# A change to a kernel

A Trainium2 kernel in raw Bass. Each change is traced through the code before it is run; then its result is given, and at the end why.

## The inputs

From the reference program:

~~~python
kernel_name = 'mk_gnn_preln_d4_gnn_r16_9e0f8b'
~~~

The reference program's inputs, by name, type and shape:

~~~text
x: float32 [6250, 96]
src: int32 [100000]
dst: int32 [100000]
L0_gnn_qW: float32 [96, 96]
L0_gnn_kW: float32 [96, 96]
L0_gnn_vW: float32 [96, 96]
L1_gnn_W: float32 [96, 96]
L1_gnn_b: float32 [96]
L3_gnn_W1: float32 [96, 96]
L3_gnn_b1: float32 [96]
L3_gnn_W2: float32 [96, 96]
L3_gnn_b2: float32 [96]
~~~

## The kernel

This version passes the check below. Parts that the changes do not touch are left out, as marked.

~~~python
from contextlib import ExitStack, contextmanager
import concourse.bass as bass
from concourse import mybir
ALU = mybir.AluOpType
ACT = mybir.ActivationFunctionType
AX = mybir.AxisListType
F32, F16, BF16, F8 = mybir.dt.float32, mybir.dt.float16, mybir.dt.bfloat16, mybir.dt.float8e4
I32, U8 = mybir.dt.int32, mybir.dt.uint8
P = 128
NODES, EDGES, D, HEADS = 6250, 100000, 96, 4
DH = D // HEADS
TILES = -(-NODES // P)
LAST = NODES - (TILES - 1) * P
GROUP = 2 * P
GROUPS = -(-NODES // GROUP)
WIDE = GROUPS * GROUP
PAIRS = (TILES + 1) // 2
BTILES = 2 * PAIRS
RUN = 36
CAP = P * RUN
SCAN = 125
COLS = EDGES // SCAN
CHUNK = 5
CHUNKS = GROUPS // CHUNK
AV = D + HEADS + 1
RING = 7
# ... lines 27 to 31 left out
EPS_LN, EPS_ATT, EPS_MSG = 1e-5, 1e-8, 1e-7
STEPS, ALPHA, BETA = 10, 0.1, 0.9
THETA = BETA ** STEPS + ALPHA * sum(BETA ** i for i in range(STEPS))
class Sig:
    def __init__(self, ctx, nc, name):
        self.sem = ctx.enter_context(nc.semaphore(name))
        self.count = 0
        self.frames = []
    def now(self, more=0):
        value = self.count + more
        for i, per in self.frames:
            if per:
                value = i * per + value
        return self, value
    def by(self, ins, n=1):
        ins.then_inc(self.sem, n)
        self.count += n
        return self.now()
def wait(eng, *tokens):
    for sig, value in tokens:
        if not isinstance(value, int) or value > 0:
            eng.wait_ge(sig.sem, value)
def settle(eng, spare):
    eng.sem_inc(spare.sem, 1)
class Net:
    def __init__(self, nc, ctx):
        self.nc = nc
        self.v, self.a, self.pe, self.pool, self.sp = nc.vector, nc.scalar, nc.tensor, nc.gpsimd, nc.sync
        self.sigs = []
        def sig(name):
            self.sigs.append((name, Sig(ctx, nc, name)))
            return self.sigs[-1][1]
        self.sv, self.sa, self.se, self.sg = sig("sv"), sig("sa"), sig("se"), sig("sg")
# ... lines 65 to 77 stand in the diff
    def buf(self, ctx, name, shape, dt):
        return ctx.enter_context(self.nc.sbuf_tensor(name, shape, dt))
    def bank(self, ctx, name, dt=F32):
        return ctx.enter_context(self.nc.psum_tensor(name, [P, 2048 // mybir.dt.size(dt)], dt))
    def V(self, ins):
        return self.sv.by(ins)
    def A(self, ins):
        return self.sa.by(ins)
    def E(self, ins):
        return self.se.by(ins)
    def G(self, ins):
        return self.sg.by(ins)
    def meet(self, *engines):
        own = [(self.v, self.sv), (self.a, self.sa), (self.pe, self.se), (self.pool, self.sg)]
        for e in engines:
            for _, s in own:
                wait(e, s.now())
    @contextmanager
    def loop(self, trips, **per):
        start = {n: s.count for n, s in self.sigs}
        if self.se.frames:
            for e in (self.v, self.a, self.pe, self.pool, self.sp):
                settle(e, self.spare)
        with self.nc.Fori(0, trips) as i:
            for n, s in self.sigs:
                s.frames.append((i, per.get(n, 0)))
            yield i
        found = {n: s.count - start[n] for n, s in self.sigs if s.count != start[n]}
        if found != per:
            raise ValueError(f"increments in one pass: {found}")
        for n, s in self.sigs:
            s.frames.pop()
            s.count = start[n] + trips * per.get(n, 0)
def over(ap, n):
    return ap.unsqueeze(2).to_broadcast([ap.shape[0], ap.shape[1], n])
def under(ap, n):
    return ap.unsqueeze(1).to_broadcast([ap.shape[0], n, ap.shape[1]])
def layernorm_relu(n, s):
    v, a = n.v, n.a
    m, var, rstd = s.col
    n.meet(v, a)
    t = n.V(v.tensor_reduce(m[:], s.X[:], AX.X, ALU.add))
    wait(v, t)
    t = n.V(v.tensor_scalar(m[:], m[:], 1.0 / D, None, ALU.mult))
    wait(v, t)
    t = n.V(v.tensor_tensor(s.H[:], s.X[:], over(m[:], D), ALU.subtract))
    wait(a, t)
    t = n.A(a.square(s.T, s.H[:]))
    wait(v, t)
    t = n.V(v.tensor_reduce(var[:], s.T, AX.X, ALU.add))
    wait(v, t)
    t = n.V(v.tensor_scalar(var[:], var[:], 1.0 / D, EPS_LN, ALU.mult, ALU.add))
    t = inv_sqrt(n, rstd, var, t)
    wait(v, t)
    return n.V(v.scalar_tensor_tensor(s.H[:], s.H[:], 0.0, over(rstd[:], D), ALU.max, ALU.mult))
def inv_sqrt(n, y, x, t):
    wait(n.a, t)
    t = n.A(n.a.sqrt(y[:], x[:]))
    wait(n.v, t)
    return n.V(n.v.reciprocal(y[:], y[:]))
def linear(n, s, name, src, w, cols, bias, finish, **per):
    a, pe, nc = n.a, n.pe, n.nc
    rows_in = D + 1 if bias else D
    n.meet(n.v, a, pe, n.pool)
    with ExitStack() as ctx:
        tr = [n.bank(ctx, f"{name}_tr{i}") for i in range(2)]
        mm = [n.bank(ctx, f"{name}_mm{i}") for i in range(4)]
        with n.loop(BODIES, **per) as i:
            n.meet(n.v, a, pe)
# ... lines 147 to 165 left out
def bucket_edges(n, s, src_in, dst_in):
    v, a, pe, pool, sp, nc = n.v, n.a, n.pe, n.pool, n.sp, n.nc
    with ExitStack() as ctx:
# ... lines 169 to 172 left out
        first = n.buf(ctx, "first", [1, GROUPS], I32)
# ... lines 174 to 182 left out
        bt = n.buf(ctx, "bt", [P, TILES, RUN], BF16)
# ... lines 184 to 191 left out
        sp.dma_start(dall[:], dst_in.rearrange("(p e) -> p e", p=SCAN)).then_inc(n.ld.sem, 16)
        n.ld.count += 16
        wait(v, n.ld.now())
        for g in range(GROUPS):
            t = n.V(v.tensor_scalar(junk[:], dall[:], float(g * GROUP), None, ALU.is_lt, ALU.add,
                                    accum_out=below[:, g:g + 1]))
# ... lines 198 to 203 left out
        t = n.V(v.tensor_copy(first[:], first_f[:]))
        wait(sp, t)
        for g in range(GROUPS):
            at = sp.value_load(first[0:1, g:g + 1], min_val=0, max_val=EDGES - CAP)
            for buf_, arr in ((es, src_in), (ed, dst_in)):
                sp.dma_start(buf_[:, g, :], arr[bass.ds(at, CAP)].rearrange("(p r) -> p r", p=P)).then_inc(n.ld.sem, 16)
        n.ld.count += 32 * GROUPS
        t = n.G(pool.iota(base[:], [[GROUP, GROUPS]], base=0, channel_multiplier=0,
# ... lines 212 to 216 left out
        wait(v, n.ld.now())
        t = n.V(v.tensor_tensor(dloc[:], ed[:], over(base[:], RUN), ALU.subtract))
        wait(v, t)
        t = n.V(v.tensor_scalar(valid[:], dloc[:], float(GROUP - 1), None, ALU.is_le))
        wait(v, t)
        t = n.V(v.scalar_tensor_tensor(valid[:], dloc[:], 0.0, valid[:], ALU.is_ge, ALU.mult))
        wait(v, t)
        n.V(v.tensor_scalar(dloc[:], dloc[:], 1.0, None, ALU.add))
        t = n.V(v.tensor_scalar(ti[:], es[:], P - 1, None, ALU.bitwise_and))
        wait(v, t)
        t = n.V(v.tensor_scalar(sloc[:], ti[:], 1.0, None, ALU.add))
# ... lines 228 to 230 left out
        t = n.V(v.scalar_tensor_tensor(tile1[:], ti[:], 1.0, valid[:], ALU.add, ALU.mult))
        number = s.count1[:, 0:TILES]
        flat = "p k r -> p (k r)"
        with n.loop(GROUPS, sv=5 + RUN, sg=2, se=1 + RUN, sa=1) as g:
            n.meet(v, a, pe, pool)
            t_b = n.V(v.tensor_tensor(bt[:], over(number, RUN), under(tile1[:, g, :], TILES), ALU.is_equal))
            wait(v, t_b)
            wait(pool, t_b)
            for i, val in enumerate((sloc, dloc)):
                t_vals = n.G(pool.tensor_tensor(vals[:, :, i, :], bt[:].rearrange("p k r -> p r k"),
                                                over(val[:, g, :], TILES), ALU.mult))
            t = n.V(v.tensor_tensor_scan(seen[:].rearrange(flat), keep[:].rearrange(flat), bt[:].rearrange(flat), 0.0,
                                         ALU.mult, ALU.add))
            wait(pe, t)
            t = n.E(pe.matmul(pp[:, 0:TILES], s.tri[:], seen[:, :, RUN - 1], start=True, stop=True))
            wait(v, t)
            t = n.V(v.tensor_tensor(prod[:], seen[:], over(pp[:, 0:TILES], RUN), ALU.add))
            wait(v, t)
            t = n.V(v.tensor_tensor(prod[:], prod[:], bt[:], ALU.mult))
            wait(v, t)
            t = n.V(v.tensor_reduce(rank[:], prod[:].rearrange("p k r -> p r k"), AX.X, ALU.add))
            wait(v, t)
            for r in range(RUN):
                t = n.V(v.tensor_scalar(onerank[:, r, :], s.count1[:, 0:P], rank[:, r:r + 1], None, ALU.is_equal))
                if r == 0:
                    wait(pe, t_vals)
                wait(pe, t)
                te = n.E(pe.matmul(po[:, 0:2 * TILES], onerank[:, r, :], vals[:, r, :, :].rearrange("p i k -> p (i k)"),
                                   start=r == 0, stop=r == RUN - 1))
            wait(a, te)
            n.A(a.activation(s.slots[:, :, 0:TILES, g],
                             po[:, 0:2 * TILES].rearrange("p (i k) -> p i k", i=2), ACT.Copy))
        n.meet(v, a, pe, pool)
        t = n.V(v.tensor_scalar(base[:], base[:], -1.0, None, ALU.add))
        wait(v, t)
        n.V(v.scalar_tensor_tensor(s.idx[:], s.slots[:, 1, :, :], 1.0,
                                   under(base[:], BTILES), ALU.max, ALU.add))
        t = n.V(v.tensor_scalar(s.slotmax[:], s.slots[:, 0, :, :].rearrange("p k g -> p (k g)"), 0.5, None,
                                ALU.is_gt, ALU.add, accum_out=s.full[:]))
        wait(pe, t)
        t = n.E(pe.matmul(pc[0:1, 0:1], s.ones[:, 0:1], s.full[:], start=True, stop=True))
# ... lines 272 to 471 stand in the diff
    if not panels:
        wait(sp, n.done.now())
    def body(i):
        used0, free0, done0 = n.used.now(), n.free.now(), n.done.now()
        for r in range(RING):
            if panels or r == RING - 1:
                wait(sp, (n.done, done0[1] + (r + 1) - RING))
            else:
                wait(sp, (n.used, used0[1] + (r + 1) - (RING - 1)))
            settle(sp, n.spare)
            slot = s.ring[:, r, :]
            if panels:
                src = mat[RING * i + r, :, 0:PANEL]
                n.ring[r].by(sp.dma_start(slot, src), 16)
            else:
                src = mat[r * RING:(r + 1) * RING, :, bass.ds(i * (RING * P), RING * P)].rearrange("t p e -> p t e")
                n.ring[r].by(sp.dma_start(slot.rearrange("p (t e) -> p t e", t=RING), src), 16)
        w8 = s.ring[:].bitcast(F8)
        if panels:
            for r in range(RING):
                wait(pe, n.ring[r].now(), (n.free, free0[1] + (r + 1) - RING))
                settle(pe, n.spare)
                w = w8[:, r, :].rearrange("p (k e) -> p k e", e=P)
                for k in range(TILES):
                    t = pe.matmul(ps[r][:, 0:cols], w[:, k, :], U[:, k, 0:cols], start=k == 0, stop=k == TILES - 1)
                t = n.done.by(t)
                finish(i, r, ps[r], t)
        else:
            ends = []
            for r in range(RING):
                wait(pe, n.ring[r].now())
                settle(pe, n.spare)
                w = w8[:, r, :].rearrange("p (t j e) -> p t j e", t=RING, j=RING)
                for q in range(RING):
                    for j in range(RING):
                        if r == 0 and q == 0:
                            wait(pe, (n.free, free0[1] + (j + 1) - RING))
                            settle(pe, n.spare)
                        t = pe.matmul(ps[j][:, 0:cols], w[:, q, j, :], U[:, r * RING + q, 0:cols],
                                      start=r == q == 0, stop=r == q == RING - 1)
                        if r == q == RING - 1:
                            ends.append(n.done.by(t))
                if r < RING - 1:
                    n.used.by(t)
# ... lines 516 to 518 left out
def split16(n, src, U, at, t):
    v, a = n.v, n.a
    hi = U[:, :, at:at + D]
    wait(a, t)
    t = n.A(a.activation(hi, src, ACT.Copy))
# ... lines 524 to 526 left out
    return n.A(a.activation(U[:, :, at + D:at + 2 * D], src, ACT.Copy, scale=LO))
def softmax_dense(n, s, ps):
    v, a = n.v, n.a
    t_h = layernorm_relu(n, s)
    with ExitStack() as ctx:
# ... lines 532 to 539 left out
        t = n.A(a.activation(s.T, s.H[:], ACT.Exp))
# ... lines 541 to 565 left out
        with n.loop(BODIES, used=RING - 1, free=RING, done=RING, sv=7 * RING, sa=RING,
                    **{f"ring{r}": 16 for r in range(RING)}) as i:
# ... lines 568 to 593 left out
def appnp_dense(n, s, ps):
# ... lines 595 to 597 left out
    with ExitStack() as ctx:
# ... lines 599 to 625 left out
        per = dict(free=RING, done=RING, sv=2 * RING, sa=4 * RING,
# ... lines 627 to 673 left out
        with n.loop(BODIES, sv=2 * RING, sa=RING, **ring_per) as i:
# ... lines 675 to 689 left out
        for part in range(3):
# ... lines 691 to 710 left out
        with n.loop(BODIES, sv=3 * RING, sa=RING, **ring_per) as i:
# ... lines 712 to 733 left out
def split_q_keep_kv(n, s, kvall, qf):
    def finish(i, j, p_, t):
        tile = bass.ds(RING * i + j, 1)
        v, a = n.v, n.a
        wait(v, t, n.sv.now())
# ... lines 739 to 741 left out
        for part in range(3):
# ... lines 743 to 750 left out
def gnn(nc, x_in, src_in, dst_in, qw, kw, vw, w1, b1, w31, b31, w32, b32, out):
    with ExitStack() as top:
        n = Net(nc, top)
        v, a, pe, pool, sp = n.v, n.a, n.pe, n.pool, n.sp
        s = Store()
        s.kv_d = nc.dram_tensor("kv_rows", [NODES, 2 * D], F32).ap()
        s.c_d = nc.dram_tensor("adjacency", [BTILES, P, WIDE], U8).ap()
        s.t_d = nc.dram_tensor("adjacency_t", [BTILES, P, WIDE], U8).ap()
        s.X = n.buf(top, "X", [P, TILES, D], F32)
        s.H = n.buf(top, "H", [P, TILES, D], F32)
        s.R = n.buf(top, "T", [P, BTILES, D], F32)
        s.T = s.R[:, 0:TILES, :]
        s.ident = n.buf(top, "ident", [P, P], F32)
        s.identb = n.buf(top, "identb", [P, P], BF16)
        s.count1 = n.buf(top, "count1", [P, GROUP], BF16)
        s.tri = n.buf(top, "tri", [P, P], BF16)
        s.ones = n.buf(top, "ones", [P, P], F32)
        s.odeg = n.buf(top, "odeg", [P, BTILES], F32)
        s.ideg = n.buf(top, "ideg", [P, TILES], F32)
        s.most = n.buf(top, "most_all", [P, 1], F32)
        s.full = n.buf(top, "full", [P, 1], F32)
        fits = n.buf(top, "fits", [1, 1], I32)
        s.filled = n.buf(top, "filled", [1, 1], F32)
        s.col = [n.buf(top, f"col{i}", [P, TILES], F32) for i in range(3)]
# ... lines 775 to 778 left out
        t = n.V(v.memset(s.X[:, TILES - 1, :], 0.0))
        for i, w in enumerate((qw, kw, vw)):
            sp.dma_start(wq[:, i * D:(i + 1) * D], w).then_inc(n.ld.sem, 16)
        for b_, w, bias in zip(wl, (w1, w31, w32), (b1, b31, b32)):
            sp.dma_start(b_[0:D, :], w).then_inc(n.ld.sem, 16)
            sp.dma_start(b_[D:D + 1, :], bias.rearrange("(a n) -> a n", a=1)).then_inc(n.ld.sem, 16)
        sp.dma_start(s.X[:, 0:TILES - 1, :],
                     x_in[0:NODES - LAST, :].rearrange("(k p) f -> p k f", p=P)).then_inc(n.ld.sem, 16)
        wait(sp, t)
        sp.dma_start(s.X[0:LAST, TILES - 1, :], x_in[NODES - LAST:NODES, :]).then_inc(n.ld.sem, 16)
        n.ld.count += 16 * 11
        t_loaded = n.ld.now()
        n.G(pool.memset(s.ones[:], 1.0))
        n.G(pool.memset(s.ident[:], 0.0))
        t = n.G(pool.iota(s.count1[:], [[1, GROUP]], base=1, channel_multiplier=0,
                          allow_small_or_imprecise_dtypes=True))
        wait(pool, t)
        n.G(pool.affine_select(out=s.ident[:], in_=s.ident[:], compare_op=ALU.not_equal, fill=1.0, base=0,
                               pattern=[[-1, P]], channel_multiplier=1))
        t_const = n.G(pool.affine_select(out=s.tri[:], in_=s.ones[:], compare_op=ALU.is_gt, fill=0.0, base=0,
                                         pattern=[[1, P]], channel_multiplier=-1))
        wait(v, t_const, t_loaded)
        n.V(v.tensor_copy(s.identb[:], s.ident[:]))
        n.V(v.memset(s.aT[D:D + 1, :], 1.0))
        wait(pe, t_const, t_loaded)
        wait(a, t_loaded)
        layernorm_relu(n, s)
        with ExitStack() as ctx:
            s.q3 = n.buf(ctx, "q3", [P, BTILES, 3, D], BF16)
            s.slots = n.buf(ctx, "slots", [P, 2, BTILES, GROUPS], F32)
            s.idx = n.buf(ctx, "idx", [P, BTILES, GROUPS], I32)
            s.slotmax = n.buf(ctx, "slotmax", [P, BTILES * GROUPS], BF16)
            n.V(v.memset(s.q3[:, TILES:BTILES, :, :], 0.0))
            n.V(v.memset(s.slots[:, :, TILES:BTILES, :], 0.0))
            with ExitStack() as c2:
                kvall = n.buf(c2, "kvall", [P, TILES, 2 * D], F32)
                qf = n.buf(c2, "qf", [P, D], F32)
                linear(n, s, "qkv", s.H, wq, 3 * D, False, split_q_keep_kv(n, s, kvall, qf),
                       sv=7 * RING, sa=3, se=2 * RING)
                wait(sp, n.sv.now())
                sp.dma_start(s.kv_d[0:NODES - LAST, :].rearrange("(k p) f -> p k f", p=P),
                             kvall[:, 0:TILES - 1, :]).then_inc(n.ld.sem, 16)
                sp.dma_start(s.kv_d[NODES - LAST:NODES, :], kvall[0:LAST, TILES - 1, :]).then_inc(n.ld.sem, 16)
                n.ld.count += 32
# ... lines 823 to 829 stand in the diff
            wait(pe, n.sv.now())
            t = n.E(pe.matmul(pf[0:1, 0:P], s.most[:], s.ident[:], start=True, stop=True))
            wait(v, t)
            t = n.V(v.tensor_reduce(high[:], pf[0:1, 0:P], AX.X, ALU.max))
            wait(v, t)
            t = n.V(v.tensor_scalar(high[:], high[:], EXACT, None, ALU.is_le))
            wait(v, t)
            t = n.V(v.tensor_scalar(s.filled[:], s.filled[:], float(EDGES), None, ALU.is_equal))
            wait(v, t)
            t = n.V(v.tensor_tensor(fits[:], s.filled[:], high[:], ALU.mult))
            for e in (v, a, pe, pool, sp):
                wait(e, t)
            dense = nc.values_load(fits[0:1, 0:1], min_val=0, max_val=1)
            n.meet(v, a, pe, pool, sp)
        before = [sig.count for _, sig in n.sigs]
        with nc.If(dense > 0):
            dense_layers(n, s, wl, out)
        for (_, sig), count in zip(n.sigs, before):
            sig.count = count
        with nc.Else():
            edge_layers(n, s, wq, wl, src_in, dst_in, out)
def add_attention(n, s):
    t = n.V(n.v.tensor_tensor(s.X[:], s.X[:], s.H[:], ALU.add))
    wait(n.v, t)
    n.V(n.v.tensor_tensor(s.X[:], s.X[:], s.T, ALU.add))
def store_x(n, s, out):
    wait(n.sp, n.sv.now())
    n.sp.dma_start(out[0:NODES - LAST, :].rearrange("(k p) f -> p k f", p=P),
                   s.X[:, 0:TILES - 1, :]).then_inc(n.ld.sem, 16)
    n.sp.dma_start(out[NODES - LAST:NODES, :], s.X[0:LAST, TILES - 1, :]).then_inc(n.ld.sem, 16)
    n.ld.count += 32
    wait(n.sp, n.ld.now())
def dense_layers(n, s, wl, out):
    add_attention(n, s)
    with ExitStack() as ctx:
        s.ring = n.buf(ctx, "ring", [P, RING, PANEL], U8)
        with ExitStack() as banks:
            ps = [n.bank(banks, f"sum1_{j}") for j in range(RING)]
            softmax_dense(n, s, ps)
        linear(n, s, "l1", s.T, wl[0], D, True, add_to_x(n, s), sv=RING, sa=3, se=2 * RING)
        with ExitStack() as banks:
            ps = [n.bank(banks, f"sum2_{j}") for j in range(RING)]
            appnp_dense(n, s, ps)
            gcn_dense(n, s, ps)
        linear(n, s, "l3a", s.T, wl[1], D, True, relu_to_h(n, s), sa=3 + RING, se=2 * RING)
        with ExitStack() as banks:
            ps = [n.bank(banks, f"sum3_{j}") for j in range(RING)]
            gcn_second_dense(n, s, ps)
        linear(n, s, "l3b", s.T, wl[2], D, True, relu_add_to_x(n, s), sv=RING, sa=3, se=2 * RING)
    store_x(n, s, out)
class Edges:
    def __init__(self, n, s, ctx, src_in, dst_in):
        self.n, self.s = n, s
        self.src = n.buf(ctx, "e_src", [SCAN, COLS], I32)
        self.dst = n.buf(ctx, "e_dst", [SCAN, COLS], I32)
        self.ix = n.buf(ctx, "e_ix", [SCAN, 2], I32)
        self.rel = n.buf(ctx, "e_rel", [SCAN, 1], F32)
        self.hot = n.buf(ctx, "e_hot", [SCAN, P], F32)
        self.count0 = n.buf(ctx, "e_count0", [SCAN, P], F32)
        self.row = n.buf(ctx, "e_row", [SCAN, 3 * D], F32)
        self.msg = n.buf(ctx, "e_msg", [SCAN, 2 * D + 1], F32)
        self.sc = n.buf(ctx, "e_sc", [SCAN, HEADS], F32)
        self.acc = n.buf(ctx, "e_acc", [P, TILES, 2 * D + 1], F32)
        self.ps = n.bank(ctx, "e_ps")
        self.m_d = n.nc.dram_tensor("e_pairs", [TILES * P, 2 * D + 1], F32).ap()
        self.u_d = n.nc.dram_tensor("e_rows", [TILES * P, D], F32).ap()
        for b, arr in ((self.src, src_in), (self.dst, dst_in)):
            n.sp.dma_start(b[:], arr.rearrange("(p e) -> p e", p=SCAN)).then_inc(n.ld.sem, 16)
        n.ld.count += 32
        n.V(n.v.tensor_scalar(self.count0[:], s.count1[0:SCAN, 0:P], 1.0, None, ALU.subtract))
        wait(n.v, n.ld.now())
        wait(n.pool, n.ld.now())
    def publish(self, table, rows):
        n = self.n
        n.meet(n.sp)
        n.sp.dma_start(table.rearrange("(k p) f -> p k f", p=P), rows).then_inc(n.ld.sem, 16)
        n.ld.count += 16
        for e in (n.v, n.a, n.pool):
            wait(e, n.ld.now())
    def sum(self, loads, key, width, message=None, **per):
# ... lines 910 to 914 left out
        per = {"sv": per.get("sv", 0) + 1 + 3 * TILES, "sa": per.get("sa", 0), "se": TILES,
               "sg": len(loads), "kv0": 16 * len(loads)}
        with n.loop(COLS, **{k: c for k, c in per.items() if c}) as e:
# ... lines 918 to 925 left out
            wait(v, n.kv[0].now())
            wait(a, n.kv[0].now())
            wait(pe, n.kv[0].now())
            if message is not None:
                message()
            with n.loop(TILES, sv=3, se=1) as b:
# ... lines 932 to 938 left out
                part = acc[:, bass.ds(b, 1), :].rearrange("p a d -> p (a d)")
                n.V(v.tensor_tensor(part, part, self.ps[:, 0:width], ALU.add))
        n.meet(v, a, pe, pool)
def edge_layers(n, s, wq, wl, src_in, dst_in, out):
    v, a, nc = n.v, n.a, n.nc
    with ExitStack() as ctx:
# ... lines 945 to 951 left out
        n.sp.dma_start(q_d.rearrange("(k p) f -> p k f", p=P), qkv[:]).then_inc(n.ld.sem, 16)
        n.ld.count += 16
        for e in (v, a, n.sp, n.pool):
            wait(e, n.ld.now())
    with ExitStack() as ctx:
        E = Edges(n, s, ctx, src_in, dst_in)
        E.q_d = q_d
        kv = n.buf(ctx, "e_kv", [SCAN, 3 * D], F32)
        wide = n.buf(ctx, "e_wide", [P, TILES, 2 * D + 1], F32)
# ... lines 961 to 1008 left out
        with n.loop(STEPS, sv=1 + COLS * (1 + 3 * TILES) + 2, se=COLS * TILES, sg=COLS, kv0=16 * COLS, ld=16):
# ... lines 1010 to 1018 left out
        for name, w, finish, per in (("e_l3a", wl[1], relu_to_h, dict(sa=3 + RING)),
                                     ("e_l3b", wl[2], relu_add_to_x, dict(sv=RING, sa=3))):
# ... lines 1021 to 1032 left out
def kernel(**inputs):
# ... lines 1034 to 1038 left out
    for name in _INS:
        arr = np.ascontiguousarray(inputs[name])
        arrays[f"in_{name}_dram"] = arr
        args.append(nc.dram_tensor(f"in_{name}_dram", arr.shape, mybir.dt.from_np(arr.dtype), kind="ExternalInput").ap())
    for i, (shape, dtype) in enumerate(_OUTS):
        args.append(nc.dram_tensor(f"out_{i}_dram", shape, mybir.dt.from_np(np.dtype(dtype)), kind="ExternalOutput").ap())
# ... lines 1045 to 1047 left out
~~~

## The check

Each version is built for the chip and then run in the instruction-level simulator with its race detector on. The run must end, and the outputs must be finite and agree with the reference within bounds. A version can fail by a data race, a semaphore race, a deadlock, NaN or inf, wrong values, a read of memory that it has not written, or a refusal by the build. The simulator fills memory that was never written with NaN and refuses most reads of bytes that still belong to an earlier tile.

## Change 1, to the kernel above

~~~diff
--- before.py
+++ after.py
@@ -65,13 +65,12 @@
         self.ld = sig("ld")
         self.kv = [sig("kv0"), sig("kv1")]
         self.row = sig("row")
-        self.stored = sig("stored")
         self.spare = Sig(ctx, nc, "spare")
         self.used = sig("used")
         self.free = sig("free")
         self.done = sig("done")
         self.ring = [sig(f"ring{r}") for r in range(RING)]
-        for s, start in ((self.se, 1), (self.stored, 1), (self.used, RING - 1), (self.free, RING),
+        for s, start in ((self.se, 1), (self.used, RING - 1), (self.free, RING),
                          (self.done, RING)):
             self.pe.sem_inc(s.sem, start)
             s.count = start
@@ -272,200 +271,227 @@
         wait(v, t)
         n.V(v.tensor_copy(s.filled[:], pc[0:1, 0:1]))
         n.meet(v, a, pe, pool)
-def attention_and_adjacency(n, s):
-    v, a, pe, pool, sp = n.v, n.a, n.pe, n.pool, n.sp
-    with ExitStack() as ctx:
-        ix = [n.buf(ctx, f"ix{i}", [P, GROUPS], I32) for i in range(2)]
-        sd = [n.buf(ctx, f"sd{i}", [P, 2, GROUPS], F32) for i in range(2)]
-        q3 = [n.buf(ctx, f"q3_{i}", [P, 3, D], BF16) for i in range(2)]
-        kv = [n.buf(ctx, f"kv_{i}", [P, GROUPS, 2 * D], F32) for i in range(2)]
-        row = [n.buf(ctx, f"row_{i}", [P, WIDE], F8) for i in range(2)]
-        col = [n.buf(ctx, f"col_{i}", [P, 2 * GROUPS, P], F8) for i in range(2)]
-        hs = [n.buf(ctx, f"hs{i}", [P, CHUNK, P], BF16) for i in range(2)]
-        hd = [n.buf(ctx, f"hd{i}", [P, CHUNK, GROUP], BF16) for i in range(2)]
-        hsT = [n.buf(ctx, f"hsT{i}", [P, CHUNK, P], BF16) for i in range(2)]
-        hs32 = [n.buf(ctx, f"hs32_{i}", [P, CHUNK, P], F32) for i in range(3)]
-        qk = [n.buf(ctx, f"qk{i}", [P, CHUNK * D], F32) for i in range(2)]
-        sc = [n.buf(ctx, f"sc{i}", [P, CHUNK * HEADS], F32) for i in range(2)]
-        wv = [n.buf(ctx, f"wv{i}", [P, CHUNK, AV], F32) for i in range(2)]
-        rden = n.buf(ctx, "rden", [P, HEADS], F32)
-        most = n.buf(ctx, "most", [P, 2 * (GROUPS // 2 + 1)], F32)
-        pt = n.bank(ctx, "pt", BF16)
-        pq = [n.bank(ctx, f"pq{i}") for i in range(2)]
-        pr = n.bank(ctx, "pr")
-        pa = [n.bank(ctx, f"pa{i}") for i in range(4)]
-        units = GROUPS // 2 + 1
-        n.meet(v, a, pe, pool)
-        for i in range(2):
-            n.V(v.memset(wv[i][:, :, AV - 1:AV], 1.0))
-        n.V(v.memset(most[:], 0.0))
-        n.V(v.memset(s.most[:], 0.0))
-        n.meet(v, a, pe, pool)
-        PER = dict(sv=178, sa=58, se=220, sg=2, kv0=16 * GROUPS, kv1=16 * GROUPS, row=64, stored=1)
-        with n.loop(PAIRS, **PER) as i:
-            n.meet(v, a, pe)
-            t_kvread = [None, None]
-            end_row, end_col, q_in, sd_in = [None, None], [None, None], [None, None], [None, None]
-            wait(v, n.stored.now())
-            wait(a, n.stored.now())
-            kv_here = [n.kv[b].now(16 * GROUPS) for b in range(2)]
-            for b in range(2):
-                sd_in[b] = n.V(v.tensor_copy(sd[b][:], s.slots[:, :, 2 * i + b, :]))
-                q_in[b] = n.A(a.activation(q3[b][:], s.q3[:, 2 * i + b, :, :], ACT.Copy))
-            onehot, turned, summed, queried, evacuated = {}, {}, {}, {}, {}
-            stepq, exped, weighted, adj_read = {}, {}, {}, {}
-            n_ch = 2 * CHUNKS
-            unit = 0
-            pa_free = [None] * 4
-            for c in range(n_ch + 3):
-                if c < n_ch:
-                    b, k = c // CHUNKS, c % 2
-                    if c in (0, CHUNKS):
-                        wait(v, sd_in[b])
-                    if c >= 2:
-                        wait(v, turned[c - 2], adj_read[c - 2], summed32[c - 2])
-                    else:
-                        summed32 = {} if c == 0 else summed32
-                    for g in range(CHUNK):
-                        at = (c % CHUNKS) * CHUNK + g
-                        n.V(v.tensor_scalar(hs[k][:, g, :], s.count1[:, 0:P], sd[b][:, 0, at:at + 1], None, ALU.is_equal))
-                        t = n.V(v.tensor_scalar(hd[k][:, g, :], s.count1[:], sd[b][:, 1, at:at + 1], None, ALU.is_equal))
-                    onehot[c] = t
-                if c < n_ch:
-                    wait(pe, onehot[c])
-                    if c >= 1:
-                        wait(pe, q_turned[c - 1])
-                    for g in range(CHUNK):
-                        t = n.E(pe.transpose(pt[:, g * P:(g + 1) * P], hs[k][:, g, :], s.identb[:]))
-                    turned[c] = t
-                    if c == 0:
-                        q_turned = {}
-                    wait(a, t)
-                    q_turned[c] = n.A(a.activation(hsT[k][:].rearrange("p g e -> p (g e)"), pt[:, 0:CHUNK * P], ACT.Copy))
-                    if c >= 3:
-                        wait(a, summed[c - 3])
-                    summed32[c] = n.A(a.activation(hs32[c % 3][:], hs[k][:], ACT.Copy))
-                    jobs = []
-                    for g in range(CHUNK):
-                        at = (c % CHUNKS) * CHUNK + g
-                        half = at % 2
-                        if half == 0:
-                            units_here = (unit % 4, (unit + 1) % 4)
-                            unit += 2
-                        for which in range(2):
-                            pbank = units_here[which]
-                            if half == 0 and pa_free[pbank] is not None:
-                                wait(pe, pa_free[pbank])
-                            if which == 0:
-                                t = n.E(pe.matmul(pa[pbank][:, half * GROUP:(half + 1) * GROUP], hs[k][:, g, :],
-                                                  hd[k][:, g, :], start=True, stop=True))
-                            else:
-                                for m in range(2):
-                                    t = n.E(pe.matmul(pa[pbank][:, half * GROUP + m * P:half * GROUP + (m + 1) * P],
-                                                      hd[k][:, g, m * P:(m + 1) * P], hs[k][:, g, :],
-                                                      start=True, stop=True))
-                            if half == 1 or at == GROUPS - 1:
-                                jobs.append((which, at - half, half + 1, pbank, t, b))
-                                pa_free[pbank] = None
-                                held = jobs[-1]
-                                width = held[2] * GROUP
-                                if which == 0:
-                                    wait(v, t)
-                                    settle(v, n.spare)
-                                    o = row[b][:, held[1] * GROUP:held[1] * GROUP + width]
-                                    u = (held[1] // 2) + b * units
-                                    pa_free[pbank] = n.V(v.tensor_scalar(o, pa[pbank][:, 0:width], 0.0, None, ALU.add,
-                                                                         ALU.max, accum_out=most[:, u:u + 1],
-                                                                         saturate=False))
-                                    end_row[b] = pa_free[pbank]
-                                else:
-                                    wait(a, t)
-                                    settle(a, n.spare)
-                                    o = col[b][:, 2 * held[1]:2 * held[1] + width // P, :].rearrange("p m e -> p (m e)")
-                                    pa_free[pbank] = n.A(a.activation(o, pa[pbank][:, 0:width], ACT.Copy, saturate=False))
-                                    end_col[b] = pa_free[pbank]
-                    adj_read[c] = t
-                if 1 <= c <= n_ch:
-                    e = c - 1
-                    b, k = e // CHUNKS, e % 2
-                    if e in (0, CHUNKS):
-                        wait(pe, q_in[b])
-                    wait(pe, q_turned[e])
-                    if e >= 2:
-                        wait(pe, stepq[e - 2])
-                    for g in range(CHUNK):
-                        for part in range(3):
-                            t = pe.matmul(pq[k][:, g * D:(g + 1) * D], hsT[k][:, g, :], q3[b][:, part, :],
-                                          start=part == 0, stop=part == 2)
-                    queried[e] = n.E(t)
-                    if e in (0, CHUNKS):
-                        wait(v, kv_here[b])
-                    wait(v, queried[e])
-                    g0 = (e % CHUNKS) * CHUNK
-                    t = n.V(v.tensor_tensor(qk[k][:].rearrange("p (g d) -> p g d", d=D),
-                                            pq[k][:, 0:CHUNK * D].rearrange("p (g d) -> p g d", d=D),
-                                            kv[b][:, g0:g0 + CHUNK, 0:D], ALU.mult))
-                    stepq[e] = t
-                    wait(v, t)
-                    t = n.V(v.tensor_reduce(sc[k][:], qk[k][:].rearrange("p (h d) -> p h d", d=DH), AX.X, ALU.add))
-                    wait(v, t)
-                    t = n.V(v.tensor_scalar(sc[k][:], sc[k][:], 10.0, -10.0, ALU.min, ALU.max))
-                    wait(a, t)
-                    if e >= 2:
-                        wait(a, summed[e - 2])
-                    exped[e] = n.A(a.activation(wv[k][:, :, D:D + HEADS], sc[k][:].rearrange("p (g h) -> p g h", h=HEADS),
-                                                ACT.Exp))
-                if 2 <= c <= n_ch + 1:
-                    e = c - 2
-                    b, k = e // CHUNKS, e % 2
-                    g0 = (e % CHUNKS) * CHUNK
-                    wait(v, exped[e])
-                    t = n.V(v.tensor_tensor(
-                        wv[k][:, :, 0:D].rearrange("p g (h d) -> p g h d", d=DH),
-                        kv[b][:, g0:g0 + CHUNK, D:2 * D].rearrange("p g (h d) -> p g h d", d=DH),
-                        wv[k][:, :, D:D + HEADS].unsqueeze(3).to_broadcast([P, CHUNK, HEADS, DH]), ALU.mult))
-                    t_kvread[b] = t
-                    wait(pe, t)
-                    if e == CHUNKS:
-                        wait(pe, pr_read)
-                    for g in range(CHUNK):
-                        first, last = g0 + g == 0, g0 + g == GROUPS - 1
-                        t = pe.matmul(pr[:, 0:AV], hs32[e % 3][:, g, :], wv[k][:, g, :], start=first, stop=last)
-                    summed[e] = n.E(t)
-                    if e % CHUNKS == CHUNKS - 1:
-                        wait(v, summed[e], n.sv.now())
-                        t = n.V(v.tensor_scalar(rden[:], pr[:, D:D + HEADS], EPS_ATT, None, ALU.add))
-                        wait(v, t)
-                        t = n.V(v.reciprocal(rden[:], rden[:]))
-                        wait(v, t)
-                        n.V(v.tensor_tensor(s.R[:, 2 * i + b, :].rearrange("p (h d) -> p h d", d=DH),
-                                            pr[:, 0:D].rearrange("p (h d) -> p h d", d=DH), over(rden[:], DH), ALU.mult))
-                        pr_read = n.V(v.tensor_copy(s.odeg[:, bass.ds(2 * i + b, 1)], pr[:, AV - 1:AV]))
-            wait(v, n.sv.now())
-            t = n.V(v.tensor_reduce(rden[:, 0:1], most[:], AX.X, ALU.max))
-            wait(v, t)
-            n.V(v.tensor_tensor(s.most[:], s.most[:], rden[:, 0:1], ALU.max))
-            for b in range(2):
-                for t in (end_row[b], end_col[b]):
-                    wait(sp, t)
-                    settle(sp, n.spare)
-                n.row.by(sp.dma_start(s.c_d[2 * i + b, :, :], row[b][:].bitcast(U8)), 16)
-                n.row.by(sp.dma_start(s.t_d[2 * i + b, :, :], col[b][:].bitcast(U8).rearrange("p m e -> p (m e)")), 16)
-            wait(sp, n.row.now())
-            sp.sem_inc(n.stored.sem, 1)
-            n.stored.count += 1
-            for b in range(2):
-                sig, value = t_kvread[b]
-                wait(pool, (sig, value - PER["sv"]))
-                t = n.G(pool.tensor_copy(ix[b][:], s.idx[:, 2 * i + b, :]))
-                wait(pool, t)
-                settle(pool, n.spare)
-                for g in range(GROUPS):
-                    n.kv[b].by(pool.indirect_dma_start(kv[b][:, g, :], None, s.kv_d,
-                                                       bass.IndirectOffsetOnAxis(ap=ix[b][:, g:g + 1], axis=0)), 16)
-        n.meet(v, a, pe, pool, sp)
-        for e in (v, a, pe, pool, sp):
-            wait(e, n.row.now())
+def attention_and_adjacency(n, s, ctx):
+    nc, v, a, pe, pool, sp = n.nc, n.v, n.a, n.pe, n.pool, n.sp
+    CP = 2 * CHUNKS
+    UP = GROUPS // 2 + 1
+    HOT32 = 5
+    class Stage:
+        def __init__(self, name, per):
+            self.sem, self.per = ctx.enter_context(nc.semaphore(name)), per
+            pe.sem_inc(self.sem, per)
+        def at(self, pair, e):
+            return self, pair * self.per + (e + 1 + self.per)
+        def by(self, ins):
+            ins.then_inc(self.sem, 1)
+    hot, turned, copied, wide = (Stage(f"at_{x}", CP) for x in ("hot", "turned", "copied", "wide"))
+    queried, scored, clipped, exped = (Stage(f"at_{x}", CP) for x in ("queried", "scored", "clipped", "exped"))
+    weighted, summed = Stage("at_weighted", CP), Stage("at_summed", CP)
+    q_in, normed, stored = Stage("at_q_in", 2), Stage("at_normed", 2), Stage("at_stored", 2)
+    built_c, built_t, out_c, out_t = (Stage(f"at_{x}", 2 * UP) for x in ("built_c", "built_t", "out_c", "out_t"))
+    ix = [n.buf(ctx, f"ix{i}", [P, GROUPS], I32) for i in range(2)]
+    sd = [n.buf(ctx, f"sd{i}", [P, 2, GROUPS], F32) for i in range(2)]
+    q3 = [n.buf(ctx, f"q3_{i}", [P, 3, D], BF16) for i in range(2)]
+    kv = [n.buf(ctx, f"kv_{i}", [P, GROUPS, 2 * D], F32) for i in range(2)]
+    row = [n.buf(ctx, f"row_{i}", [P, WIDE], F8) for i in range(2)]
+    col = [n.buf(ctx, f"col_{i}", [P, 2 * GROUPS, P], F8) for i in range(2)]
+    hs = [n.buf(ctx, f"hs{i}", [P, CHUNK, P], BF16) for i in range(2)]
+    hd = [n.buf(ctx, f"hd{i}", [P, CHUNK, GROUP], BF16) for i in range(2)]
+    hsT = [n.buf(ctx, f"hsT{i}", [P, CHUNK, P], BF16) for i in range(2)]
+    hs32 = [n.buf(ctx, f"hs32_{i}", [P, CHUNK, P], F32) for i in range(HOT32)]
+    qk = [n.buf(ctx, f"qk{i}", [P, CHUNK * D], F32) for i in range(2)]
+    sc = [n.buf(ctx, f"sc{i}", [P, CHUNK * HEADS], F32) for i in range(2)]
+    wv = [n.buf(ctx, f"wv{i}", [P, CHUNK, AV], F32) for i in range(2)]
+    rden = [n.buf(ctx, f"rden{i}", [P, HEADS], F32) for i in range(2)]
+    most = n.buf(ctx, "most", [P, 2 * UP], F32)
+    pt = n.bank(ctx, "pt", BF16)
+    pq = [n.bank(ctx, f"pq{i}") for i in range(2)]
+    pr = n.bank(ctx, "pr")
+    pa = [n.bank(ctx, f"pa{i}") for i in range(4)]
+    def gather(X, b):
+        wait(pool, weighted.at(X, CHUNKS * (b + 1) - 1 - CP))
+        t = n.G(pool.tensor_copy(ix[b][:], s.idx[:, 2 * X + b, :]))
+        wait(pool, t)
+        settle(pool, n.spare)
+        for g in range(GROUPS):
+            pool.indirect_dma_start(kv[b][:, g, :], None, s.kv_d, bass.IndirectOffsetOnAxis(
+                ap=ix[b][:, g:g + 1], axis=0)).then_inc(n.kv[b].sem, 16)
+    def store(X, b):
+        for t in (out_c.at(X, UP * (b + 1) - 1), out_t.at(X, UP * (b + 1) - 1)):
+            wait(sp, t)
+            settle(sp, n.spare)
+        sp.dma_start(s.c_d[2 * X + b, :, :], row[b][:].bitcast(U8)).then_inc(n.row.sem, 16)
+        sp.dma_start(s.t_d[2 * X + b, :, :], col[b][:].bitcast(U8).rearrange("p m e -> p (m e)")).then_inc(n.row.sem, 16)
+        wait(sp, (n.row, X * 64 + 32 * (b + 1)))
+        sp.sem_inc(stored.sem, 1)
+    def units(e):
+        g1 = (e % CHUNKS + 1) * CHUNK
+        return [(g // 2 + UP * (e // CHUNKS), g - g % 2, g % 2 + 1)
+                for g in range(g1 - CHUNK, g1) if g % 2 == 1 or g == GROUPS - 1]
+    def one_hots(X, e):
+        b, k, g0 = e // CHUNKS, e % 2, (e % CHUNKS) * CHUNK
+        if g0 == 0:
+            wait(v, hot.at(X, e - 1))
+            t = n.V(v.tensor_copy(sd[b][:], s.slots[:, :, 2 * X + b, :]))
+            wait(v, t)
+        wait(v, queried.at(X, e - 2), wide.at(X, e - 2))
+        for g in range(CHUNK):
+            v.tensor_scalar(hs[k][:, g, :], s.count1[:, 0:P], sd[b][:, 0, g0 + g:g0 + g + 1], None, ALU.is_equal)
+            t = v.tensor_scalar(hd[k][:, g, :], s.count1[:], sd[b][:, 1, g0 + g:g0 + g + 1], None, ALU.is_equal)
+        hot.by(t)
+    def turn(X, e):
+        wait(pe, hot.at(X, e), copied.at(X, e - 1))
+        for g in range(CHUNK):
+            t = pe.transpose(pt[:, g * P:(g + 1) * P], hs[e % 2][:, g, :], s.identb[:])
+        turned.by(t)
+    def copy_turned(X, e):
+        wait(a, turned.at(X, e), queried.at(X, e - 2))
+        copied.by(a.activation(hsT[e % 2][:].rearrange("p g e -> p (g e)"), pt[:, 0:CHUNK * P], ACT.Copy))
+    def copy_wide(X, e):
+        wait(a, hot.at(X, e), summed.at(X, e - HOT32))
+        wide.by(a.activation(hs32[e % HOT32][:], hs[e % 2][:], ACT.Copy))
+    def copy_q(X, b):
+        wait(a, queried.at(X, CHUNKS * (b + 1) - 1 - CP))
+        q_in.by(a.activation(q3[b][:], s.q3[:, 2 * X + b, :, :], ACT.Copy))
+    def query(X, e):
+        b, k = e // CHUNKS, e % 2
+        wait(pe, copied.at(X, e), scored.at(X, e - 2))
+        if e % CHUNKS == 0:
+            wait(pe, q_in.at(X, b))
+        for g in range(CHUNK):
+            for part in range(3):
+                t = pe.matmul(pq[k][:, g * D:(g + 1) * D], hsT[k][:, g, :], q3[b][:, part, :],
+                              start=part == 0, stop=part == 2)
+        queried.by(t)
+    def build(X, e):
+        k, b, g0 = e % 2, e // CHUNKS, (e % CHUNKS) * CHUNK
+        for g in range(CHUNK):
+            at = g0 + g
+            u, half = at // 2 + UP * b, at % 2
+            last = half == 1 or at == GROUPS - 1
+            bc, bt = pa[2 * (u % 2)], pa[2 * (u % 2) + 1]
+            if half == 0:
+                wait(pe, out_c.at(X, u - 2), out_t.at(X, u - 2))
+            t = pe.matmul(bc[:, half * GROUP:(half + 1) * GROUP], hs[k][:, g, :], hd[k][:, g, :], start=True, stop=True)
+            if last:
+                built_c.by(t)
+            for m in range(2):
+                t = pe.matmul(bt[:, half * GROUP + m * P:half * GROUP + (m + 1) * P],
+                              hd[k][:, g, m * P:(m + 1) * P], hs[k][:, g, :], start=True, stop=True)
+            if last:
+                built_t.by(t)
+    def evacuate_c(X, e):
+        b = e // CHUNKS
+        if e % CHUNKS == 0:
+            wait(v, stored.at(X, b - 2))
+        for u, g, count in units(e):
+            wait(v, built_c.at(X, u), out_c.at(X, u - 1))
+            settle(v, n.spare)
+            out_c.by(v.tensor_scalar(row[b][:, g * GROUP:(g + count) * GROUP], pa[2 * (u % 2)][:, 0:count * GROUP],
+                                     0.0, most[:, u:u + 1], ALU.add, ALU.max, accum_out=most[:, u:u + 1],
+                                     saturate=False))
+    def evacuate_t(X, e):
+        b = e // CHUNKS
+        if e % CHUNKS == 0:
+            wait(a, stored.at(X, b - 2))
+        for u, g, count in units(e):
+            wait(a, built_t.at(X, u))
+            settle(a, n.spare)
+            out_t.by(a.activation(col[b][:, 2 * g:2 * (g + count), :].rearrange("p m e -> p (m e)"),
+                                  pa[2 * (u % 2) + 1][:, 0:count * GROUP], ACT.Copy, saturate=False))
+    def score(X, e):
+        b, k, g0 = e // CHUNKS, e % 2, (e % CHUNKS) * CHUNK
+        if g0 == 0:
+            wait(v, (n.kv[b], X * (16 * GROUPS) + 16 * GROUPS))
+        wait(v, queried.at(X, e), clipped.at(X, e - 2), exped.at(X, e - 2))
+        scored.by(v.tensor_tensor(qk[k][:].rearrange("p (g d) -> p g d", d=D),
+                                  pq[k][:, 0:CHUNK * D].rearrange("p (g d) -> p g d", d=D),
+                                  kv[b][:, g0:g0 + CHUNK, 0:D], ALU.mult))
+        wait(v, scored.at(X, e))
+        t = n.V(v.tensor_reduce(sc[k][:], qk[k][:].rearrange("p (h d) -> p h d", d=DH), AX.X, ALU.add))
+        wait(v, t)
+        clipped.by(v.tensor_scalar(sc[k][:], sc[k][:], 10.0, -10.0, ALU.min, ALU.max))
+    def exponent(X, e):
+        k = e % 2
+        wait(a, clipped.at(X, e), summed.at(X, e - 2))
+        exped.by(a.activation(wv[k][:, :, D:D + HEADS], sc[k][:].rearrange("p (g h) -> p g h", h=HEADS), ACT.Exp))
+    def weigh(X, e):
+        b, k, g0 = e // CHUNKS, e % 2, (e % CHUNKS) * CHUNK
+        wait(v, exped.at(X, e))
+        weighted.by(v.tensor_tensor(
+            wv[k][:, :, 0:D].rearrange("p g (h d) -> p g h d", d=DH),
+            kv[b][:, g0:g0 + CHUNK, D:2 * D].rearrange("p g (h d) -> p g h d", d=DH),
+            wv[k][:, :, D:D + HEADS].unsqueeze(3).to_broadcast([P, CHUNK, HEADS, DH]), ALU.mult))
+    def total(X, e):
+        b, k, g0 = e // CHUNKS, e % 2, (e % CHUNKS) * CHUNK
+        wait(pe, weighted.at(X, e), wide.at(X, e))
+        if g0 == 0:
+            wait(pe, normed.at(X, b - 1))
+        for g in range(CHUNK):
+            t = pe.matmul(pr[:, 0:AV], hs32[e % HOT32][:, g, :], wv[k][:, g, :],
+                          start=g0 + g == 0, stop=g0 + g == GROUPS - 1)
+        summed.by(t)
+    def normalize(X, e):
+        b = e // CHUNKS
+        wait(v, summed.at(X, e), normed.at(X, b - 2))
+        t = n.V(v.tensor_scalar(rden[b][:], pr[:, D:D + HEADS], EPS_ATT, None, ALU.add))
+        wait(v, t)
+        t = n.V(v.reciprocal(rden[b][:], rden[b][:]))
+        wait(v, t)
+        n.V(v.tensor_tensor(s.R[:, 2 * X + b, :].rearrange("p (h d) -> p h d", d=DH),
+                            pr[:, 0:D].rearrange("p (h d) -> p h d", d=DH), over(rden[b][:], DH), ALU.mult))
+        wait(v, n.sv.now())
+        normed.by(v.tensor_copy(s.odeg[:, bass.ds(2 * X + b, 1)], pr[:, AV - 1:AV]))
+    def step(X, c, first=False):
+        def behind(stages, lag):
+            e = c - lag
+            if e < 0 and not first:
+                for f in stages:
+                    f(X - 1, e + CP)
+            elif 0 <= e < CP:
+                for f in stages:
+                    f(X, e)
+        behind([one_hots], 0)
+        if (c - 4) % CP in (CHUNKS - 1, CP - 1):
+            behind([normalize], 4)
+        behind([evacuate_c, evacuate_t], 1)
+        if c % CP in (0, CHUNKS - 2) and c < CP:
+            copy_q(X, int(c > 0))
+        behind([turn, copy_turned], 0)
+        behind([query], 1)
+        behind([build], 0)
+        behind([score, exponent], 2)
+        behind([copy_wide], 0)
+        behind([weigh, total], 3)
+        if c % CHUNKS == 0:
+            behind([lambda x, e: store(x, e // CHUNKS)], 1)
+    n.meet(v, a, pe, pool)
+    for i in range(2):
+        n.V(v.memset(wv[i][:, :, AV - 1:AV], 1.0))
+    n.V(v.memset(most[:], 0.0))
+    n.meet(v, a, pe, pool)
+    LAG = 4
+    for b in range(2):
+        gather(0, b)
+    for c in range(LAG):
+        step(0, c, first=True)
+    with n.loop(PAIRS - 1, sv=18, sg=2) as i:
+        for b in range(2):
+            gather(i + 1, b)
+        for c in range(LAG, CP):
+            step(i, c, first=True)
+        for c in range(LAG):
+            step(i + 1, c)
+    for c in range(LAG, CP + LAG):
+        step(PAIRS - 1, c, first=True)
+    n.row.count += 64 * PAIRS
+    for sig in n.kv:
+        sig.count += 16 * GROUPS * PAIRS
+    n.meet(v, a, pe, pool, sp)
+    for e in (v, a, pe, pool, sp):
+        wait(e, (n.row, 64 * PAIRS), normed.at(PAIRS - 1, 1), out_t.at(PAIRS - 1, 2 * UP - 1))
+    t = n.V(v.tensor_reduce(s.most[:], most[:], AX.X, ALU.max))
+    n.meet(v, a, pe, pool, sp)
 def aggregate(n, s, ps, panels, U, cols, finish):
     pe, sp = n.pe, n.sp
     mat = s.t_d if panels else s.c_d
@@ -823,7 +849,7 @@
                 for e in (v, pool, sp, a):
                     wait(e, n.ld.now())
             bucket_edges(n, s, src_in, dst_in)
-            attention_and_adjacency(n, s)
+            attention_and_adjacency(n, s, ctx)
         with ExitStack() as ctx:
             pf = n.bank(ctx, "pf")
             high = n.buf(ctx, "high", [1, 1], F32)
~~~

### Trace

1. Hunks in order.
 - Hunk 1 drops the `stored` Sig and its initial increment on `pe`.
 - Hunk 2 replaces `attention_and_adjacency`. It adds 17 Stage semaphores primed by `pe.sem_inc`, takes the caller's `ctx`, grows `hs32` from 3 to 5 copies and `rden` from 1 to 2, and keeps 8 banks (`pt`, 2 `pq`, `pr`, 4 `pa`). The work becomes stage functions issued by `step` at lags 0 to 4, across the pair boundary; the loop has PAIRS-1 trips with `sv=18, sg=2`, a prologue of 4 steps and an epilogue of 10.
 - Hunk 3 passes `ctx` at the call.

2. Constants: TILES = 49, GROUPS = 25, PAIRS = 25, BTILES = 50, CHUNKS = 5, so CP = 10 and UP = 13. A Stage starts at `per`, and `at(pair, e)` is `pair * per + e + 1 + per`. Event e of pair 0 on a CP stage is therefore met at 11 + e, and event u on `out_c` at 27 + u.

3. Removed name: does anything still use `n.stored`? The printed uses were all in the replaced function, and the new `stored` is a local Stage. On the printed lines this is clean.

4. Space. The new function's buffers per partition are: ix 200, sd 400, q3 1152, kv 38400, row 12800, col 12800, hs 2560, hd 5120, hsT 2560, hs32 12800, qk 3840, sc 160, wv 4040, rden 32, most 104; together 96968 bytes. X, H and T take 56832; q3, slots, idx and slotmax take 46300; the small printed constants take 3048. That makes 203148 before `wq`, `wl` and `s.aT`, whose allocations are left out. The Trainium skill's SBUF page leaves about 208 KiB usable, so about 9700 bytes remain for them. The total cannot be closed, but nothing printed overruns it.

5. The loop's count check, `found != per`. Steps 4 to 9 of pair i issue on `n.V`: one `sd` copy at c = 5, six reduces in `score`, three in `normalize` at c = 8. Steps 0 to 3 of pair i+1 issue one `sd` copy, four reduces, and three in `normalize` at c = 3. The sum is 1+6+3+1+4+3 = 18, which equals `sv=18`. Two gathers give `sg=2`. The builder's check is satisfied.

6. Priming. Could a consumer's increment overtake `pe.sem_inc`? For `q_in`, A waits only for `queried >= 5`, and `queried` is primed before `q_in`, so A's first increment is not ordered after PE's priming. PE waits `q_in.at(0, 0)` = 3 after its own priming of 2, so the wait needs A's increment in either order. How the detector judges two unordered increments is not shown; this is only a possible mark.

7. Reuse of gathered data: `gather(X + 1, b)` waits `weighted.at(X + 1, CHUNKS * (b + 1) - 1 - CP)`. For X+1 = 1 and b = 0 that is 10 + (4 - 10) + 11 = 15, which is `weigh(0, 4)` done. `kv[0]` is then no longer read, and V already passed its `kv` wait, so `ix[0]` is free too.

8. Issue order per engine inside `step(X, c)`, since each engine's queue follows the code.
 - V: `one_hots(c)`, `normalize(c-4)` when due, `evacuate_c(c-1)`, `score(c-2)`, `weigh(c-3)`.
 - A: `evacuate_t(c-1)`, `copy_q`, `copy_turned(c)`, `exponent(c-2)`, `copy_wide(c)`.
 - PE: `turn(c)`, `query(c-1)`, `build(c)`, `total(c-3)`.
 Question: does any wait point forward round a cycle?

9. First trip of `build`. At e = 0 the groups are 0..4. Group 4 opens u = 2 and waits `out_c.at(0, 0)` and `out_t.at(0, 0)`. Those come from `evacuate_c(0)` and `evacuate_t(0)`, issued in step 1. V reaches step 1 through `one_hots(1)`, whose waits `queried.at(0, -1)` = 10 and `wide.at(0, -1)` = 10 are met by priming. A reaches it after `copy_turned(0)`, whose turn preceded the build. PE resumes. So `build(c)` can need V to be already in step c+1, which is sound only if nothing ahead of `evacuate_c(c)` in that step needs PE work placed after `build(c)`.

10. Which chunks need this? A unit must open in a chunk whose u-2 is also evacuated by that chunk. Chunk index 1 (groups 5..9) evacuates units 2, 3, 4 and opens 3 and 4, which need only 1 and 2. Unit 2 finishes in this chunk, so u = 4 (group 8) needs V's `evacuate_c(1)` in step 2. Index 2 (groups 10..14) evacuates 5 and 6, and group 14 opens 7, needing 5 from the same chunk. Early steps have no `normalize`, so c = 1 and c = 2 of pair 0 pass.

11. `normalize` is due when `(c - 4) % CP in (CHUNKS - 1, CP - 1)`. At c = 8, (8-4) % 10 = 4, so `normalize(X, 4)` stands in V's step 8, ahead of `evacuate_c(X, 7)`. It begins with `wait(v, summed.at(X, e), normed.at(X, b - 2))`; for pair 0 that is `summed >= 15`. Priming 10 plus totals 0..3 gives 14, so `total(0, 4)` is required. That is issued in PE's step 7, by `behind([weigh, total], 3)`, after `behind([build], 0)`, which is `build(0, 7)`.

12. Run `build(0, 7)`: g0 = (7 % 5) * 5 = 10, b = 1. Group 10 opens u = 18 (needs 16), group 12 opens u = 19 (needs 17). `evacuate_c(6)` in step 7 supplies 15, 16 and 17. Group 14 has half = 0 and u = 14 // 2 + 13 = 20, so PE meets `wait(pe, out_c.at(X, u - 2), ...)` with `out_c >= 45`. Through u = 17 the value is 26 + 18 = 44. The missing increment is u = 18, and `units(7)` yields 18 and 19, so it belongs to `evacuate_c(0, 7)` in V's step 8.

13. The circle: PE stands in `build(0, 7)` before group 14 until V evacuates u = 18. V's step 8 passes `one_hots(8)`, since `query(6)` preceded the build, then stands in `normalize(0, 4)` until `total(0, 4)`. That total lies behind the blocked wait in PE's queue. The skill's PE reordering only pulls weight loads ahead; matmuls stay in program order, so `total(4)` cannot pass. No other increment reaches `out_c`. The cycle closes on every schedule, in the first loop pass.

14. Remaining places, briefly. `hs32[e % HOT32]` is guarded by `summed.at(X, e - HOT32)`, and 10 is a multiple of 5, so the slot stays consistent over pairs. `pq[k]` is guarded by `scored.at(X, e - 2)`, `pt` by `copied.at(X, e - 1)`, and `pr` by `normed.at(X, b - 1)`. The last `normalize` meets the same pattern at c = 3 of the next pair, against `build(2)`.

15. Weighing: the priming of `q_in` is at most a possible detector mark, and the space sum leaves room. The circular wait at step 7/8 of pair 0 holds whatever the timing. The forecast is that the run stops with PE waiting on `out_c` and V on `summed`.

Verdict before the run: it deadlocks (chance of passing: 4 in 100).

### Result

The version deadlocked.

~~~text
DeadlockException: Deadlock detected!
simulate(): machine quiescent with 5 timeline(s) still parked — deadlock:
  Core 0: PE waits for DVE, DVE waits for PE.
  The program has branches, so an instruction said to be still to come may never run.
  Core 0: PE is stuck at I-2720 (EventSemaphore, just before kernel.py:375): at_out_c (Sem134) is 44 and must be >= 45. DVE I-2185 (TensorScalarPtr, kernel.py:390) adds 1 on each pass of its loop, and DVE is stuck in that loop at I-2769; 44 more instructions would add to it.
  Core 0: DVE is stuck at I-2769 (EventSemaphore, just before kernel.py:437): at_summed (Sem128) is 14 and must be >= 15. PE I-2319 (Matmult, kernel.py:431) adds 1 on each pass of its loop, and PE is stuck in that loop at I-2720; 18 more instructions would add to it.
  Core 0: ACT is stuck at I-2827 (EventSemaphore, just before kernel.py:349): at_turned (Sem120) is 18 and must be >= 19. PE I-2227 (Matmult, kernel.py:345) adds 1 on each pass of its loop, and PE is stuck in that loop at I-2720; 15 more instructions would add to it.
  Core 0: SP is stuck at I-3209 (EventSemaphore, just before kernel.py:323): at_out_c (Sem134) is 44 and must be >= 52. DVE I-2185 (TensorScalarPtr, kernel.py:390) adds 1 on each pass of its loop, and DVE is stuck in that loop at I-2769; 44 more instructions would add to it.
  Core 0: PL is stuck at I-12485 (FusedRegOps, just before kernel.py:313): at_weighted (Sem127) is 15 and must be >= 20. DVE I-2312 (TensorTensor, kernel.py:421) adds 1 on each pass of its loop, and DVE is stuck in that loop at I-2769; 18 more instructions would add to it.
~~~

## Trying a fix

Step 13's circle, with step 12's numbers, is this message: PE lacks the 45th `at_out_c`, DVE the 15th `at_summed`; ACT, SP and PL wait behind those two. V must evacuate before `normalize`, which also cures step 14's case at c = 3.

~~~diff
--- before.py
+++ after.py
@@ -453,7 +453,7 @@
                     f(X, e)
         behind([one_hots], 0)
+        behind([evacuate_c, evacuate_t], 1)
         if (c - 4) % CP in (CHUNKS - 1, CP - 1):
             behind([normalize], 4)
-        behind([evacuate_c, evacuate_t], 1)
         if c % CP in (0, CHUNKS - 2) and c < CP:
             copy_q(X, int(c > 0))
~~~

Before `evacuate_c(7)`, V's step 8 now needs only `queried` and `wide` of chunk 6, both ahead of the blocked wait. `build(7)` then ends, `total(4)` follows, and `normalize(4)` still precedes `total(5)`. Buffers and `sv=18` stay the same. The deadlock may have hidden a fault in later pairs or in the values, such as the `most` operand beside `accum_out`, so some doubt remains. Chance of passing: 82 in 100.

The patched version passed the check.

The run confirms that evacuating first cures the circle, at c = 3 of later pairs too, though it was not run on a chip. `normalize` gives up its place ahead of the evacuation. The cause's "V must evacuate before `normalize`" is too strong: by the printed lines, issuing `total` before `build` on PE would also break the circle (untested). The page does not show whether the run took `dense_layers` or `edge_layers`. If it took `edge_layers`, the pass does not settle the `most` operand. If it took `dense_layers`, the pass checks what was written to `row`, but a maximum that came out too low would still pass the `is_le` test.

## Why change 1 failed

The deciding rule, in-order queues, comes from the Trainium skill's PSUM page: VectorE is strict FIFO, and PE reordering pulls only LDWEIGHTS ahead while MATMULs keep program order. Before the change each unit's evacuation was issued inside the group loop, before any later group's `pa_free` wait, and `normalize`'s work came right after its own chunk's total. A chip would hang too (not run).

The trace in hindsight. Steps 11 to 13 decided it, and the message bears them out. Step 10's list of chunks is incomplete: index 3 (u = 9 needs u = 7) and index 4 (u = 12 needs u = 10) also open a unit that waits for one evacuated by the same chunk. No `normalize` stands ahead of those evacuations, so the verdict is unchanged.

Step 4's space doubt is settled, since the program was built and ran. Step 6's doubt about priming `q_in` is settled as well: the wait for 3 counts both the priming and A's first increment, so their mutual order does not matter, and the patched version keeps that priming and passed. Step 14's second case, `normalize` at c = 3 against `build(2)`, was not reached in the failing run; the same reordering covers it, and the patched version ran through it. Steps 3 and 4 rested partly on left-out lines, and both limit their findings to what is printed.

To carry over. When a software pipeline is re-cut into lagged stages, write each engine's issue order for neighbouring steps, and for every wait check that the instruction meeting it does not sit, directly or through other engines, behind a wait on something that the waiting engine issues only after its own wait.
